# A change to a kernel

A Trainium2 kernel in raw Bass. Each change is traced through the code before it is run; then its result is given, and at the end why.

## The inputs

From the reference program:

~~~python
kernel_name = 'mk_lm_tower_d1_tok_ids512_r4_1aec15'
~~~

The reference program's inputs, by name, type and shape:

~~~text
x: int32 [8, 256]
fside_BSS_pre_trace: float32 [8, 256, 256]
fside_BSS_post_trace: float32 [8, 256, 256]
fside_BSS_attention: float32 [8, 256, 256]
L0_tok_latent_pre_weight: float32 [1, 256, 256]
L0_tok_latent_post_weight: float32 [1, 256, 256]
L0_tok_latent_pre_tau_s: float32 [1, 256, 256]
L0_tok_latent_post_tau_s: float32 [1, 256, 256]
L0_tok_v_w: float32 [128, 256]
L0_tok_v_b: float32 [128]
L0_attn_W_qkvb: float32 [1544, 128]
L0_attn_W_o: float32 [128, 512]
L0_attn_ln_g: float32 [128]
L0_attn_ln_b: float32 [128]
L0_ffn_and_w1: float32 [160, 160]
L0_ffn_and_b1: float32 [160]
L0_ffn_and_w2: float32 [160, 160]
L0_ffn_and_b2: float32 [160]
L0_ffn_or_w1: float32 [160, 160]
L0_ffn_or_b1: float32 [160]
L0_ffn_or_w2: float32 [160, 160]
L0_ffn_or_b2: float32 [160]
L0_ffn_xor_w1: float32 [160, 160]
L0_ffn_xor_b1: float32 [160]
L0_ffn_xor_w2: float32 [160, 160]
L0_ffn_xor_b2: float32 [160]
~~~

## The kernel

This version passes the check below. Parts that the changes do not touch are left out, as marked.

~~~python
from contextlib import ExitStack
import numpy as np
import concourse.bass as bass
from concourse import mybir
F32 = mybir.dt.float32
BF16 = mybir.dt.bfloat16
I32 = mybir.dt.int32
ALU = mybir.AluOpType
ACT = mybir.ActivationFunctionType
AX_X = mybir.AxisListType.X
P = 128
STEPS = 8
NEUR = 256
E = 128
HEADS, DH = 8, 64
NT = STEPS * NEUR // P
NPT = P // STEPS
HALVES = NEUR // P
SB = 2
CH = STEPS // SB
FEAT = 2 * 2 * DH
XW = 2 * DH + 2
QW = 4
NQ = P // 32
COMP = 2 * HEADS * STEPS + 3 * HEADS
OFF_SUM, OFF_BETA = 2 * HEADS * STEPS, 2 * HEADS * STEPS + 2 * HEADS
GE = 160
SPLIT = 3
FLAG0 = 5 * SPLIT
ROWS = FLAG0 + 3 * SPLIT * SPLIT
OPS = 3
GIN = OPS * ROWS
HC = GE + 1
DT = 0.001
EPS = 1e-5
ROUND = 12582912.0
C_ID, C_M16, C_M4, C_CAUS, C_RAMP, C_IOTA, C_PART = 0, 128, 144, 148, 212, 276, 292
C_ALL = 294
PAIRS = NT // 2
GROUPS = NT // 4
DVE_ADDS = (0, 2)
TWO_PAIRS = 50
def av(t, off, *dims, parts=P, p0=0):
    a = t[:]
    step = a.ap[0][0]
    return bass.AP(a.tensor, a.offset + p0 * step + off, [[step, parts]] + [list(d) for d in dims])
def build(nc, spk_rows, spk_cols, pre, post, att, wpre, wpost, tpre, tpost, vwT, vb, wqkvT, woT, lng, lnb,
          w1, consts, out):
    ctx = ExitStack()
    with ctx:
        def sb(name, shape, dt=F32):
            return ctx.enter_context(nc.sbuf_tensor(name, shape, dt))
        def sem(name):
            return ctx.enter_context(nc.semaphore(name))
        cst = sb("cst", [P, C_ALL])
        X = sb("X", [P, 2, 2 * HEADS * XW])
# ... lines 57 to 64 left out
        F = sb("F", [P, 2, 2 * HEADS * FEAT])
        FT = sb("FT", [P, HEADS, 2, 2, P])
# ... lines 67 to 78 left out
        hT = sb("hT", [P, 2, 512])
        h_st = sb("h_st", [P, 2, 512])
        x_st = sb("x_st", [P, 2, 512])
        hb_tok = sb("hb_tok", [P, NT * E])
        x_tok = sb("x_tok", [P, NT * E])
        xT = sb("xT", [P, NT * E])
        stat = sb("stat", [P, 4, 6])
        mv = sb("mv", [P, 2, 4, 2])
        veps = sb("veps", [P, 2, 4])
# ... lines 88 to 104 left out
        wt = sb("wt", [P, 2, 2, HEADS * STEPS])
        wexp = X[:].rearrange("p u w -> p (u w)")[:, 0:4 * HEADS * P].rearrange("p (w u h t) -> p w u h t", w=2, u=2,
                                                                               h=HEADS)
        F_flat = F[:].rearrange("p u w -> p (u w)")
        vs = F_flat[:, 0:2048].rearrange("p (w u n) -> p w u n", w=2, u=2)
        oT = F_flat[:, 2048:4096].rearrange("p (w u c t) -> p w u c t", w=2, u=2, c=4)
        junk = F_flat[:, 4096:4096 + 4 * HC].rearrange("p (n e) -> p n e", e=HC)
        z_all = FT_flat[:, 0:NT * E]
        h2_all = FT_flat[:, NT * E:2 * NT * E]
        xa = sb("xa", [P, 2 * E])
        xn = sb("xn", [P, 2 * E])
        bits = sb("bits", [P, 2 * 64])
        top = sb("top", [P, 8])
        rem = sb("rem", [P, 8])
        nib = sb("nib", [P, 2, 4])
        flag = sb("flag", [P, 2, 3])
        Ub = sb("Ub", [P, 2, ROWS], BF16)
        om = sb("om", [P, 2, OPS])
        no = sb("no", [P, 2, OPS])
        U = sb("U", [P, 2, 2, OPS, ROWS], BF16)
        UT = sb("UT", [GIN, 2, 2, P], BF16)
        ident_b = sb("ident_b", [P, P], BF16)
        w2c = sb("w2c", [P, 2, HC])
        w1b = sb("w1b", [GIN, 3 * HC], BF16)
        w1s = sb("w1s", [GIN, 3 * HC])
        opm = sb("opm", [P, 4, 3])
        anyop = sb("anyop", [P, 4])
        act2 = sb("act2", [P, 4])
        y = sb("y", [P, 8])
        res = sb("res", [P, 8])
        hot = sb("hot", [P, 8 * 16])
        comp_d = nc.dram_tensor("comp_scratch", (NT * P, COMP), F32, kind="Internal").ap()
        w_d = nc.dram_tensor("w_scratch", (NT * P, HEADS * STEPS), F32, kind="Internal").ap()
        pqk = ctx.enter_context(nc.psum_tensor("pqk", [P, 1024], F32))
        pv = ctx.enter_context(nc.psum_tensor("pv", [P, 512], F32))
        ptr = ctx.enter_context(nc.psum_tensor("ptr", [P, 2, 512], F32))
        pgr = ctx.enter_context(nc.psum_tensor("pgr", [P, 2, 512], F32))
        pms = ctx.enter_context(nc.psum_tensor("pms", [P, 512], F32))
        ident = cst[:, C_ID:C_ID + P]
        pback = [pms, pv]
        phid = [pqk[:, 0:512], pqk[:, 512:1024]]
        s_cst, s_tau, s_wgt, s_spk, s_w = (sem(n) for n in (
            "consts_in", "taus_in", "latent_weights_in", "spikes_in", "weights_in"))
        s_trace = [sem(f"trace_in{k}") for k in range(CH)]
        s_exp = sem("latent_exp_done")
        s_lat = sem("latents_ready")
        s_dve = sem("vector_step")
        s_prod, s_pre, s_dpost = sem("pool_products"), sem("pre_trace_ready"), sem("post_trace_decayed")
        s_anew, s_atr, s_aev = sem("attention_new"), sem("attention_transposed"), sem("attention_evacuated")
        s_hmm, s_hev, s_htr, s_htok = sem("h_product"), sem("h_evacuated"), sem("h_transposed"), sem("h_in_tokens")
        s_var, s_rstd, s_hb = sem("variance_ready"), sem("rstd_ready"), sem("h_plus_bias_ready")
        s_x, s_xtr, s_xT = sem("x_ready"), sem("x_transposed"), sem("xT_ready")
        s_xs, s_qk, s_v = sem("x_staged"), sem("qk_product"), sem("v_product")
        s_relu, s_bev = sem("relu_done"), sem("beta_evacuated")
        s_f, s_ftr, s_fev = sem("features_ready"), sem("features_transposed"), sem("features_evacuated")
        s_gram, s_comp = sem("gram_ready"), sem("blocks_ready")
        s_cout = [sem("blocks_stored0"), sem("blocks_stored1")]
        s_cused, s_idb = sem("blocks_read"), sem("identity_rounded")
        s_w2 = sem("second_layer_evacuated")
        s_split, s_w1 = sem("weight_split_step"), sem("weights_split")
        s_scale, s_gstep, s_gn = sem("solve_scales_ready"), sem("pool_solve_step"), sem("gn_ready")
        s_cin, s_wc, s_wout = sem("blocks_loaded"), sem("mix_weights_solved"), sem("mix_weights_stored")
        s_wt = [sem("mix_weights_loaded0"), sem("mix_weights_loaded1")]
        s_xv = [sem("x_loaded0"), sem("x_loaded1")]
        s_vp, s_vev = sem("values_projected"), sem("values_evacuated")
        s_wexp = sem("mix_weights_expanded")
        s_oT, s_oTs, s_y, s_xa = sem("out_product"), sem("out_evacuated"), sem("wo_product"), sem("residual_added")
        s_bvar, s_brstd = sem("back_variance"), sem("back_rstd")
        s_u, s_ut, s_uts = sem("mlp_in_ready"), sem("mlp_in_transposed"), sem("mlp_in_evacuated")
        s_hid, s_mlp = sem("hidden_ready"), sem("hidden_used")
        s_hot, s_res, s_out = sem("one_hot_added"), sem("result_ready"), sem("result_stored")
        s_settled = sem("wait_carried")
        block = ctx.enter_context(nc.Block())
        def settled(eng):
            eng.sem_inc(s_settled, 1)
        def store_tile(eng, t):
            eng.dma_start(out[:, t * NPT:(t + 1) * NPT, :].rearrange("t i e -> i t e"),
                          z_all[:, t * E:(t + 1) * E]).then_inc(s_out, 16)
        @block.sync
        def _(sp):
            for credit_of, n in ((s_anew, 4), (s_atr, 2), (s_aev, 2), (s_v, 2),
                                 (s_relu, 1), (s_bev, 1), (s_f, 32), (s_ftr, 16), (s_fev, 2), (s_comp, 2),
                                 (s_cout[0], 16), (s_cout[1], 16),
                                 (s_oT, 3), (s_y, 3), (s_oTs, 2), (s_wexp, 3), (s_xa, 2), (s_hid, 3), (s_vev, 1), (s_u, 1), (s_ut, 2),
                                 (s_uts, 2), (s_mlp, 2)):
                sp.sem_inc(credit_of, n)
            sp.dma_start(lat[:, 2, :], tpre.rearrange("(f p) j -> p f j", p=P)).then_inc(s_tau, 16)
            sp.dma_start(lat[:, 3, :], tpost.rearrange("(f p) j -> p f j", p=P)).then_inc(s_tau, 16)
            sp.dma_start(lat[:, 0, :], wpre.rearrange("(f p) j -> p f j", p=P)).then_inc(s_wgt, 16)
            sp.dma_start(lat[:, 1, :], wpost.rearrange("(f p) j -> p f j", p=P)).then_inc(s_wgt, 16)
            with sp.Fori(0, HALVES) as hf:
                for k in range(CH):
                    sp.wait_ge(s_anew, hf * CH + k + 1)
                    settled(sp)
                    for n, src in enumerate((pre, post, att)):
                        sp.dma_start(trace[k][n].rearrange("p (b j) -> p b j", b=SB),
                                     src[SB * k:SB * k + SB, bass.ds(hf * P, P), :].rearrange("b p j -> p b j")
                                     ).then_inc(s_trace[k], 16)
            def store_blocks(t, u):
                sp.wait_ge(s_comp, t + (1 + 2))
                settled(sp)
                sp.wait_ge(s_bev, t + (1 + 1))
                settled(sp)
                sp.dma_start(comp_d[bass.ds(t * P, P), :], comp[:, u, :]).then_inc(s_cout[u], 16)
            def by_neuron(dram, hf):
                return dram[hf * (NT * P // 2):(hf + 1) * (NT * P // 2), :].rearrange("(p s) c -> p (s c)", s=STEPS)
            def store_tiles(t0, t1):
                with sp.Fori(0, (t1 - t0) // 2) as m:
                    for u in range(2):
                        store_blocks(m * 2 + (t0 + u), u)
            def load_half(hf):
                for u in range(2):
                    sp.wait_ge(s_cout[u], hf * 64 + (64 + 16))
                if hf:
                    sp.wait_ge(s_cused, hf)
                sp.dma_start(cc[:], by_neuron(comp_d, hf)).then_inc(s_cin, 16)
            def store_mix_weights(hf):
                sp.wait_ge(s_wc, hf + 1)
                sp.dma_start(by_neuron(w_d, hf), wc[:]).then_inc(s_wout, 16)
                sp.wait_ge(s_wout, 16 * (hf + 1))
            def load_weights(p, w):
                sp.wait_ge(s_wexp, p * 2 + 1)
                settled(sp)
                for u in range(2):
                    sp.dma_start(wt[:, w, u, :], w_d[bass.ds((p * 2 + u) * P, P), :]).then_inc(s_wt[w], 16)
            def load_x(p, w):
                if p >= 2:
                    sp.wait_ge(s_vp, 2 * (p - 1))
                sp.dma_start(xv[:, w].rearrange("p u t -> p (u t)"),
                             av(xT, p * 2 * P, [1, 2 * P])).then_inc(s_xv[w], 16)
            def store(b):
                sp.wait_ge(s_res, b + 1)
                for t in range(4 * b, 4 * b + (2 if b == PAIRS // 2 - 1 else 4)):
                    store_tile(sp, t)
            store_tiles(0, NT // 2)
            load_half(0)
            store_tiles(NT // 2, NT - 2)
            store_mix_weights(0)
            for p in range(2):
                load_weights(p, p)
                load_x(p, p)
            store_blocks(NT - 2, 0)
            store_blocks(NT - 1, 1)
            load_half(1)
            for p in range(2, PAIRS):
                if p == PAIRS // 2:
                    store_mix_weights(1)
                load_weights(p, p % 2)
                load_x(p, p % 2)
                if p == PAIRS - 2:
                    store(0)
            for b in range(1, PAIRS // 2):
                store(b)
            sp.wait_ge(s_out, 16 * NT)
        @block.gpsimd
        def _(pool):
            pool.dma_start(spk_i, spk_rows.partition_broadcast(P)).then_inc(s_spk, 16)
            pool.dma_start(col_i[:], spk_cols.rearrange("(f p) b -> p f b", p=P)).then_inc(s_spk, 16)
            pool.dma_start(cst[:], consts).then_inc(s_cst, 16)
            pool.wait_ge(s_lat, 1)
            def decay(c, between=None):
                hf, k = divmod(c, CH)
                u = c % 2
                pool.wait_ge(s_trace[k], hf * 48 + 48)
                if c >= 2:
                    pool.wait_ge(s_anew, c + 3)
                nc.gpsimd.tensor_tensor(dec_post[u].rearrange("p (b j) -> p b j", b=SB),
                                        trace[k][1].rearrange("p (b j) -> p b j", b=SB),
                                        av(lat, hf * NEUR + 3 * 512, [0, SB], [1, NEUR]),
                                        ALU.mult).then_inc(s_dpost, 1)
                nc.gpsimd.tensor_tensor(new_pre[u].rearrange("p (b j) -> p b j", b=SB),
                                        trace[k][0].rearrange("p (b j) -> p b j", b=SB),
                                        av(lat, hf * NEUR + 2 * 512, [0, SB], [1, NEUR]), ALU.mult)
                nc.gpsimd.tensor_tensor(inc_pre[u].rearrange("p (b j) -> p b j", b=SB),
                                        av(spk_f, SB * k * NEUR, [NEUR, SB], [1, NEUR]),
                                        av(lat, hf * NEUR, [0, SB], [1, NEUR]), ALU.mult).then_inc(s_prod, 1)
                if between:
                    between()
                if c not in DVE_ADDS:
                    pool.wait_ge(s_prod, c + 1)
                    nc.gpsimd.tensor_tensor(new_pre[u], new_pre[u], inc_pre[u], ALU.add).then_inc(s_pre, 1)
            def h_rstd(g):
                pool.wait_ge(s_var, g + 1)
                nc.gpsimd.tensor_tensor(rstd[:, g % 2, :], veps[:, g % 2, :], mhalf[:], ALU.pow).then_inc(s_rstd, 1)
            def h_bias(g):
                nc.gpsimd.tensor_tensor(av(hb_tok, g * 512, [E, 4], [1, E]),
                                        h_st[:, g % 2, :].rearrange("p (t e) -> p t e", e=E),
                                        av(bet, 0, [0, 4], [1, E]), ALU.add).then_inc(s_hb, 1)
            for c in range(2 * CH - 2):
                decay(c)
            decay(2 * CH - 2, lambda: h_rstd(0))
            decay(2 * CH - 1)
            pool.wait_ge(s_w, 16 * 7)
            h_bias(0)
            for g in range(1, GROUPS):
                h_rstd(g)
                h_bias(g)
            for n in range(SPLIT - 1):
                nc.gpsimd.tensor_copy(w1b[:], w1s[:]).then_inc(s_split, 1)
                pool.wait_ge(s_split, 3 * n + 1)
                nc.gpsimd.tensor_tensor(w1b[:], w1b[:], av(cst, C_PART + n, [0, 3 * HC], parts=GIN),
                                        ALU.mult).then_inc(s_split, 1)
                pool.wait_ge(s_split, 3 * n + 2)
                nc.gpsimd.tensor_tensor(w1s[:], w1s[:], w1b[:], ALU.subtract).then_inc(s_split, 1)
                pool.wait_ge(s_split, 3 * n + 3)
            nc.gpsimd.tensor_copy(w1b[:], w1s[:]).then_inc(s_w1, 1)
            def form_gn(hf):
                pool.wait_ge(s_scale, hf + 1)
                gv = gn[:].rearrange("p (t h s) -> p t h s", t=STEPS, h=HEADS)
                nc.gpsimd.tensor_tensor(gv, av(cc, 0, [1, STEPS], [16, HEADS], [COMP, STEPS]),
                                        av(rsum, 0, [0, STEPS], [2, HEADS], [2 * HEADS, STEPS]),
                                        ALU.mult).then_inc(s_gstep, 1)
                pool.wait_ge(s_gstep, hf + 1)
                nc.gpsimd.tensor_tensor(gv, gv, av(bk, 0, [HEADS, STEPS], [1, HEADS], [0, STEPS]),
                                        ALU.mult).then_inc(s_gn, 1)
            def expand(p, w, u):
                if u == 0:
                    pool.wait_ge(s_wt[w], (p - w) * 16 + 32)
                    pool.wait_ge(s_oT, p * 2 + 1)
                nc.gpsimd.tensor_tensor(wexp[:, w, u].rearrange("p h (i t) -> p h i t", t=STEPS),
                                        av(wt, (2 * w + u) * 64, [STEPS, HEADS], [0, NPT], [1, STEPS]),
                                        av(cst, C_M16, [0, HEADS], [1, NPT], [0, STEPS]),
                                        ALU.mult).then_inc(s_wexp, 1)
            def power(p, n):
                pool.wait_ge(s_bvar, p * 2 + (n + 1))
                nc.gpsimd.tensor_tensor(rstd[:, n, 0:2], veps[:, n, 0:2], mhalf[:, 0:2], ALU.pow).then_inc(s_brstd, 1)
            def serve(p, w, between=None):
                power(p, 0)
                power(p, 1)
                if between is not None:
                    form_gn(between)
                expand(p + 2, w, 0)
                expand(p + 2, w, 1)
            def add_h2(b):
                pool.wait_ge(s_hot, b + 1)
                settled(pool)
                zb = av(z_all, b * 4 * E, [1, 4 * E])
                nc.gpsimd.tensor_tensor(zb, zb, av(h2_all, b * 4 * E, [1, 4 * E]), ALU.add).then_inc(s_res, 1)
            form_gn(0)
            pool.wait_ge(s_f, 32 + 16 * NT)
            for p in range(2):
                expand(p, p, 0)
                expand(p, p, 1)
            serve(0, 0, between=1)
            serve(1, 1)
            with pool.Fori(0, PAIRS // 2 - 2) as m:
                for w in range(2):
                    serve(m * 2 + (w + 2), w)
                add_h2(m)
            for p in range(PAIRS - 2, PAIRS):
                power(p, 0)
                power(p, 1)
            add_h2(PAIRS // 2 - 2)
        @block.scalar
        def _(act):
            act.wait_ge(s_tau, 32)
            nc.scalar.activation(lat[:, 2:4, :], lat[:, 2:4, :], ACT.Exp, scale=-1.0).then_inc(s_exp, 1)
            act.wait_ge(s_exp, 1)
            nc.scalar.activation(lat[:, 2:4, :], lat[:, 2:4, :], ACT.Exp, scale=-DT).then_inc(s_exp, 1)
            act.wait_ge(s_wgt, 32)
            nc.scalar.activation(lat[:, 0:2, :], lat[:, 0:2, :], ACT.Exp).then_inc(s_exp, 1)
            act.dma_start(vw[:], vwT.rearrange("(c p) e -> p c e", p=P)).then_inc(s_w, 16)
            act.dma_start(vbias[:], vb).then_inc(s_w, 16)
            act.dma_start(wqkv[:], wqkvT).then_inc(s_w, 16)
            act.dma_start(wo[:], woT.rearrange("(c p) e -> p c e", p=P)).then_inc(s_w, 16)
            act.dma_start(gam[:], lng.partition_broadcast(P)).then_inc(s_w, 16)
            act.dma_start(bet[:], lnb.partition_broadcast(P)).then_inc(s_w, 16)
            act.dma_start(w1s[:], w1).then_inc(s_w, 16)
            def evacuate_attention(c):
                hf, k = divmod(c, CH)
                act.wait_ge(s_atr, c + (1 + 2))
                for b in range(SB):
                    last = nc.scalar.activation(
                        av(attT, hf * (P * STEPS) + SB * k + b, [NEUR * STEPS, 2], [STEPS, P]),
                        ptr[:, c % 2, b * NEUR:(b + 1) * NEUR].rearrange("p (c i) -> p c i", c=2), ACT.Copy)
                last.then_inc(s_aev, 1)
            def evacuate_h(g):
                act.wait_ge(s_hmm, g + 1)
                if g >= 2:
                    act.wait_ge(s_htr, g - 1)
                nc.scalar.activation(hT[:, g % 2, :], pgr[:, g % 2, :], ACT.Identity,
                                     bias=vbias[:]).then_inc(s_hev, 1)
            def keep_x(g):
                act.wait_ge(s_x, g + 1)
                nc.scalar.activation(av(x_tok, g * 512, [1, 512]), x_st[:, g % 2, :], ACT.Copy)
                act.wait_ge(s_xtr, g + 1)
                nc.scalar.activation(av(xT, g * 512, [1, 512]), pms[:], ACT.Copy).then_inc(s_xT, 1)
                act.wait_ge(s_xT, g + 1)
            def stage(t, u):
                act.wait_ge(s_v, t + 1)
                nc.scalar.activation(xs[:, u, :], av(xT, t * P, [1, P]), ACT.Copy).then_inc(s_xs, 1)
            def evacuate_qkv(t, u):
                xv = X[:, u, :].rearrange("p (j w) -> p j w", w=XW)
                qk = pqk[:].rearrange("p (j d) -> p j d", d=DH)
                act.wait_ge(s_qk, t + 1)
                act.wait_ge(s_f, t * 16 + 16)
                for first, sign in ((2, 1.0), (2 + DH, -1.0)):
                    for js in (slice(0, HEADS), slice(HEADS, 2 * HEADS)):
                        nc.scalar.activation(xv[:, js, first:first + DH], qk[:, js], ACT.Relu, scale=sign)
                        yield
                nc.scalar.activation(xv[:, :, 0:2], qk[:, :, DH - 2:DH], ACT.Relu, scale=-1.0).then_inc(s_relu, 1)
                yield
                act.wait_ge(s_v, t + (1 + 2))
                act.wait_ge(s_cout[u], (t - u) * 8 + 16)
                nc.scalar.activation(comp[:, u, OFF_BETA:COMP], pms[:, 0:HEADS], ACT.Exp,
                                     scale=-1.0).then_inc(s_bev, 1)
                yield
            def evacuate_tile(t, u, last=False):
                qkv = evacuate_qkv(t + 1, 1 - u)
                evacuate_features(t, heads=range(1))
                some(qkv, 2)
                evacuate_features(t, qkv, range(1, 4))
                evacuate_features(t, heads=range(4, 5))
                if not last:
                    stage(t + 2, u)
                evacuate_features(t, heads=range(5, 7))
                some(qkv, 1)
                evacuate_features(t, heads=range(7, HEADS))
            def evacuate_features(t, between=iter(()), heads=range(HEADS)):
                for h in heads:
                    act.wait_ge(s_ftr, t * 8 + (16 + h + 1))
                    nc.scalar.activation(FT[:, h].rearrange("p r q t -> p (r q t)"), ptr[:, h % 2, :],
                                         ACT.Copy).then_inc(s_fev, 1)
                    next(between, None)
            def some(steps, n):
                for _ in range(n):
                    next(steps)
            for c in range(CH):
                evacuate_attention(c)
            act.wait_ge(s_w, 16 * 7)
            evacuate_h(0)
            evacuate_attention(CH)
            evacuate_h(1)
            evacuate_attention(CH + 1)
            keep_x(0)
            stage(0, 0)
            stage(1, 1)
            evacuate_attention(CH + 2)
            qkv = evacuate_qkv(0, 0)
            some(qkv, 5)
            evacuate_attention(CH + 3)
            keep_x(1)
            qkv_1 = evacuate_qkv(1, 1)
            some(qkv_1, 2)
            evacuate_h(2)
            some(qkv, 1)
            some(qkv_1, 1)
            evacuate_features(0, qkv_1, range(2))
            stage(2, 0)
            evacuate_features(0, heads=range(2, 4))
            evacuate_h(3)
            evacuate_features(0, heads=range(4, 6))
            some(qkv_1, 1)
            evacuate_features(0, heads=range(6, HEADS))
            keep_x(2)
            qkv = evacuate_qkv(2, 0)
            evacuate_features(1, qkv, range(5))
            evacuate_features(1, heads=range(5, 6))
            some(qkv, 1)
            stage(3, 1)
            evacuate_features(1, heads=range(6, 7))
            keep_x(3)
            evacuate_features(1, heads=range(7, HEADS))
            with act.Fori(0, NT // 2 - 2) as m:
                t0 = m * 2
                for u in range(2):
                    evacuate_tile(t0 + (u + 2), u)
            evacuate_tile(NT - 2, 0, last=True)
            evacuate_features(NT - 1)
            def evacuate_out(p, w):
                for u in range(2):
                    act.wait_ge(s_oT, p * 2 + (u + 1 + 3))
                    act.wait_ge(s_y, p * 2 + 1)
                    nc.scalar.activation(oT[:, w, u].rearrange("p c t -> p (c t)"), ptr[:, u, :],
                                         ACT.Copy).then_inc(s_oTs, 1)
            def evacuate_values(p, w):
                act.wait_ge(s_oT, p * 2 + 1)
                for u in range(2):
                    act.wait_ge(s_vp, p * 2 + (u + 1))
                    nc.scalar.activation(vs[:, w, u, :], pgr[:, u, :], ACT.Copy).then_inc(s_vev, 1)
            def evacuate_mlp_in(p, w):
                act.wait_ge(s_ut, p + (1 + 2))
                act.wait_ge(s_hid, p * 2 + 1)
                nc.scalar.activation(UT[:, w].rearrange("k u t -> k (u t)"), pback[w][0:GIN, 2 * P:4 * P],
                                     ACT.Copy).then_inc(s_uts, 1)
                for u in range(2):
                    act.wait_ge(s_hid, p * 2 + (u + 1 + 3))
                    nc.scalar.activation(w2c[:, u, :], phid[u][:, 2 * HC:3 * HC], ACT.Copy).then_inc(s_w2, 1)
            evacuate_values(0, 0)
            evacuate_out(0, 0)
            evacuate_values(1, 1)
            with act.Fori(0, PAIRS // 2 - 1) as m:
                for w in range(2):
                    evacuate_out(m * 2 + (w + 1), 1 - w)
                    evacuate_values(m * 2 + (w + 2), w)
                    evacuate_mlp_in(m * 2 + w, w)
            evacuate_out(PAIRS - 1, 1)
            evacuate_mlp_in(PAIRS - 2, 0)
            evacuate_mlp_in(PAIRS - 1, 1)
            act.wait_ge(s_res, PAIRS // 2)
            for t in range(NT - 2, NT):
                store_tile(act, t)
        @block.vector
        def _(dve):
            count = [0, 0]
            def step(ins):
                ins.then_inc(s_dve, 1)
                count[1] += 1
                return count[0] + count[1]
            def link(ins, meanwhile=iter(())):
                done = step(ins)
                next(meanwhile, None)
                dve.wait_ge(s_dve, done)
            nc.vector.memset(mhalf[:], -0.5)
            nc.vector.memset(Ub[:], 1.0)
            nc.vector.memset(nn[:], 0.0)
            link(nc.vector.memset(inv[:], 0.0))
            nc.vector.memset(av(inv, 0, [65, STEPS], [8, HEADS]), 1.0)
            dve.wait_ge(s_cst, 16)
            nc.vector.tensor_copy(ident_b[:], ident).then_inc(s_idb, 1)
            dve.wait_ge(s_spk, 32)
            nc.vector.tensor_copy(spk_f, spk_i)
            nc.vector.tensor_scalar(spk_m, spk_i, 0.0, None, ALU.not_equal)
            nc.vector.tensor_copy(col_f[:], col_i[:])
            nc.vector.tensor_scalar(col_m[:], col_i[:], 0.0, None, ALU.not_equal)
            dve.wait_ge(s_exp, 3)
            link(nc.vector.tensor_scalar(lat[:, 0:2, :], lat[:, 0:2, :], DT, None, ALU.mult))
            nc.vector.memset(rstd[:], 0.0).then_inc(s_lat, 1)
            def form_attention(c, between=None):
                hf, k = divmod(c, CH)
                u = c % 2
                def halves(out_, in0, col, in1, in0_fixed=None, op=ALU.add):
                    for b in range(SB):
                        js = slice(b * NEUR, (b + 1) * NEUR)
                        last = nc.vector.scalar_tensor_tensor(
                            out_[:, js], in0_fixed if in0_fixed is not None else in0[:, js],
                            av(col, hf * STEPS + SB * k + b, [1, 1]), in1[:, js], ALU.mult, op)
                    return last
                dve.wait_ge(s_dpost, c + 1)
                link(halves(new_post, None, col_f, dec_post[u], av(lat, hf * NEUR + 512, [1, NEUR])))
                link(nc.vector.tensor_tensor(mix, new_post, spk_m[:, SB * k * NEUR:SB * (k + 1) * NEUR], ALU.mult))
                if c in DVE_ADDS:
                    dve.wait_ge(s_prod, c + 1)
                    link(nc.vector.tensor_tensor(new_pre[u], new_pre[u], inc_pre[u], ALU.add))
                else:
                    dve.wait_ge(s_pre, c + 1 - sum(n < c for n in DVE_ADDS))
                link(halves(mix, new_pre[u], col_m, mix))
                if between:
                    between()
                dve.wait_ge(s_trace[k], hf * 48 + 48)
                link(nc.vector.scalar_tensor_tensor(new_post, mix, 1.0, trace[k][2], ALU.subtract, ALU.mult))
                dve.wait_ge(s_atr, c + 1)
                link(halves(anew[u], new_pre[u], col_m, new_post, op=ALU.subtract))
                nc.vector.tensor_scalar(anew[u], anew[u], -0.5, 1.5, ALU.max, ALU.min).then_inc(s_anew, 1)
            def h_statistics(g):
                u = g % 2
                dve.wait_ge(s_htr, g + 1)
                if g >= 2:
                    dve.wait_ge(s_hb, g - 1)
                nc.vector.tensor_copy(h_st[:, u, :], pms[:])
                for t in range(4):
                    last = nc.vector.bn_stats(stat[:, t, :], pms[:, t * E:(t + 1) * E])
                last.then_inc(s_htok, 1)
                dve.wait_ge(s_htok, g + 1)
                for t in range(4):
                    last = nc.vector.bn_aggr(mv[:, u, t, :], stat[:, t, :])
                link(last)
                nc.vector.tensor_scalar(veps[:, u, :], mv[:, u, :, 1], EPS, None, ALU.add).then_inc(s_var, 1)
            def h_normalise(g):
                u = g % 2
                dve.wait_ge(s_rstd, g + 1)
                if g >= 2:
                    dve.wait_ge(s_xT, g - 1)
                for t in range(4):
                    last = nc.vector.tensor_scalar(x_st[:, u, t * E:(t + 1) * E], h_st[:, u, t * E:(t + 1) * E],
                                                   mv[:, u, t, 0:1], rstd[:, u, t:t + 1], ALU.subtract, ALU.mult)
                last.then_inc(s_x, 1)
            for c in range(CH + 1):
                form_attention(c)
            form_attention(CH + 1, lambda: h_statistics(0))
            h_normalise(0)
            form_attention(CH + 2)
            h_statistics(1)
            form_attention(CH + 3)
            h_normalise(1)
            def features(t, u, js=range(2 * HEADS)):
                dve.wait_ge(s_relu, t + (1 + 1))
                dve.wait_ge(s_ftr, t * 8 + 8)
                dve.wait_ge(s_cout[u], (t - u) * 8 + 16)
                for j in js:
                    base = u * 2 * HEADS * XW + j * XW
                    nc.vector.scalar_tensor_tensor(
                        F[:, u, j * FEAT:(j + 1) * FEAT].rearrange("p (r d) -> p r d", r=2),
                        av(X, base + 2, [0, 2], [1, 2 * DH]), 1.0, av(X, base, [1, 2], [1, 2 * DH]),
                        ALU.mult, ALU.mult,
                        accum_out=comp[:, u, OFF_SUM + j:OFF_SUM + j + 1]).then_inc(s_f, 1)
            def blocks(t, u):
                dve.wait_ge(s_comp, t + 2)
                dve.wait_ge(s_gram, t + 1)
                link(nc.vector.tensor_tensor(gmask[:].rearrange("p (j i t) -> p j i t", i=QW, t=STEPS),
                                             pgr[:, u, :].rearrange("p (j i t) -> p j i t", i=QW, t=STEPS),
                                             av(cst, C_M4, [0, 2 * HEADS], [1, QW], [0, STEPS]), ALU.mult))
                nc.vector.tensor_reduce(comp[:, u, 0:OFF_SUM].rearrange("p (j t) -> p j t", t=STEPS),
                                        av(gmask, 0, [32, 2 * HEADS], [1, STEPS], [STEPS, QW]), AX_X,
                                        ALU.add).then_inc(s_comp, 1)
            T3 = STEPS * HEADS
            def solve_setup(hf):
                if hf:
                    dve.wait_ge(s_wc, hf)
                dve.wait_ge(s_cin, hf * 16 + 16)
                ccv = cc[:].rearrange("p (s c) -> p s c", c=COMP)
                nc.vector.reciprocal(rsum[:], ccv[:, :, OFF_SUM:OFF_BETA])
                link(nc.vector.tensor_scalar(beta[:], ccv[:, :, OFF_BETA:COMP], 1.0, None, ALU.add))
                rk = av(rsum, 0, [0, STEPS], [2, HEADS], [2 * HEADS, STEPS])
                an_v = an[:].rearrange("p (t h s) -> p t h s", t=STEPS, h=HEADS)
                link(nc.vector.reciprocal(beta[:], beta[:]))
                nc.vector.tensor_tensor(bk[:], beta[:], av(rsum, 0, [2 * HEADS, STEPS], [2, HEADS]),
                                        ALU.mult).then_inc(s_scale, 1)
                link(nc.vector.tensor_tensor(an_v, av(cc, 8, [1, STEPS], [16, HEADS], [COMP, STEPS]), rk, ALU.mult))
                link(nc.vector.tensor_tensor(an_v, an_v, av(rsum, 1, [2 * HEADS, STEPS], [2, HEADS], [0, STEPS]),
                                             ALU.mult))
# ... lines 626 to 633 left out
            def products(b, coef, t, n):
                return nc.vector.tensor_tensor(av(prod, b * 512, [n * n, HEADS], [n, n], [1, n]),
                                               av(inv, 0, [8, HEADS], [1, n], [T3, n]),
                                               av(coef, t * T3, [8, HEADS], [0, n], [1, n]), ALU.mult)
            def row(dst, b, t, n, negate):
                return nc.vector.tensor_reduce(av(dst, t * T3, [8, HEADS], [1, n]),
                                               av(prod, b * 512, [n * n, HEADS], [n, n], [1, n]), AX_X, ALU.add,
                                               negate=negate)
            def solve_rows(t):
                products(0, gn, t, t)
                link(products(1, an, t - 1, t))
                row(inv, 0, t, t, True)
                link(row(nn, 1, t - 1, t, False))
            def solve_end(hf):
                if hf:
                    dve.wait_ge(s_wout, 16 * hf)
                link(products(1, an, STEPS - 1, STEPS))
                link(row(nn, 1, STEPS - 1, STEPS, False))
                link(nc.vector.tensor_tensor(nn[:].rearrange("p (a u) -> p a u", u=STEPS),
                                             nn[:].rearrange("p (a u) -> p a u", u=STEPS),
                                             av(den, 0, [1, STEPS * HEADS], [0, STEPS]), ALU.mult))
                nc.vector.tensor_tensor(wc[:].rearrange("p (u h t) -> p u h t", u=STEPS, h=HEADS),
                                        av(nn, 0, [1, STEPS], [8, HEADS], [T3, STEPS]),
                                        av(beta, 0, [HEADS, STEPS], [1, HEADS], [0, STEPS]),
                                        ALU.mult).then_inc(s_wc, 1)
            def looped(passes, links):
                assert count[1] - before == links, count[1] - before
                count[:] = [0, before + passes * links]
            HT = NT // 2
# ... lines 663 to 693 left out
            def w2v(t):
                return t.rearrange("p (u e) -> p u e", u=2)
            def stats(src, n, meanwhile):
                for u in range(2):
                    last = nc.vector.bn_stats(stat[:, u, :], src[:, u * E:(u + 1) * E])
                link(last, meanwhile if n else iter(()))
                settled(dve)
                for u in range(2):
                    last = nc.vector.bn_aggr(mv[:, n, u, :], stat[:, u, :])
                link(last, meanwhile if n else iter(()))
                nc.vector.tensor_scalar(veps[:, n, 0:2], mv[:, n, 0:2, 1], EPS, None, ALU.add).then_inc(s_bvar, 1)
            def second_layer(p, w):
                dve.wait_ge(s_mlp, p * 2 + 2)
                for u in range(2):
                    dve.wait_ge(s_w2, p * 2 + (u + 1))
                    for r in range(2):
                        n = u * 2 + r
                        last = nc.vector.scalar_tensor_tensor(
                            junk[:, n, :], phid[u][:, r * HC:(r + 1) * HC], 0.0, w2c[:, u, :], ALU.max, ALU.mult,
                            accum_out=y[:, w * 4 + n:w * 4 + n + 1])
                        if r:
                            last.then_inc(s_mlp, 1)
                        yield
# ... lines 717 to 757 left out
            def some(steps, n):
                for _ in range(n):
                    next(steps, None)
            def put(col, n, src):
                stride = 5 if col < FLAG0 else 3
                return nc.vector.tensor_copy(av(Ub, col, [ROWS, 2], [stride, SPLIT], [1, n]), src)
# ... lines 764 to 824 left out
            def back(p, w, batch=iter(())):
                def others():
                    yield from second_layer(p - 1, 1 - w)
                    yield from batch
                two_norms(p, w, others())
# ... lines 830 to 850 left out
        def _(pe):
            mm, tr = nc.tensor.matmul, nc.tensor.transpose
            pe.wait_ge(s_cst, 16)
            def transpose_attention(c):
                pe.wait_ge(s_anew, c + (1 + 4))
                pe.wait_ge(s_aev, c + 1)
                for n in range(4):
                    last = tr(ptr[:, c % 2, n * P:(n + 1) * P], anew[c % 2][:, n * P:(n + 1) * P], ident)
                last.then_inc(s_atr, 1)
            def h_product(g):
                pe.wait_ge(s_aev, 2 + CH * (1 + g // 2))
                if g >= 2:
                    pe.wait_ge(s_hev, g - 1)
                for c in range(2):
                    last = mm(pgr[:, g % 2, :], vw[:, c, :], av(attT, g * 512 + c * NEUR * STEPS, [1, 512]),
                              start=(c == 0), stop=(c == 1))
                last.then_inc(s_hmm, 1)
            def h_transpose(g, betas=0):
                pe.wait_ge(s_hev, g + 1)
                if g:
                    pe.wait_ge(s_xT, g)
                if betas:
                    pe.wait_ge(s_bev, betas + 1)
                for t in range(4):
                    last = tr(pms[:, t * P:(t + 1) * P], hT[:, g % 2, t * P:(t + 1) * P], ident)
                last.then_inc(s_htr, 1)
            def x_transpose(g, betas=0):
                pe.wait_ge(s_x, g + 1)
                if betas:
                    pe.wait_ge(s_bev, betas + 1)
                for t in range(4):
                    last = tr(pms[:, t * P:(t + 1) * P], x_st[:, g % 2, t * P:(t + 1) * P], ident)
                last.then_inc(s_xtr, 1)
            def project_qk(t, u):
                pe.wait_ge(s_xs, t + 1)
                pe.wait_ge(s_relu, t + 1)
                for n in range(2):
                    last = mm(pqk[:, n * 512:(n + 1) * 512], xs[:, u, :], wqkv[:, n * 512:(n + 1) * 512],
                              start=True, stop=True)
                last.then_inc(s_qk, 1)
            def project_beta(t, u):
                pe.wait_ge(s_bev, t + 1)
                mm(pms[:, 0:HEADS], xs[:, u, :], wqkv[:, 1536:1544], start=True, stop=True).then_inc(s_v, 1)
            def gram(t, u, h):
                pe.wait_ge(s_fev, t * 8 + (h + 1 + 2))
                if h == 0:
                    pe.wait_ge(s_comp, t + 1)
                for g in range(NQ):
                    for r in range(2):
                        last = mm(pgr[32 * g:32 * g + 32, u, h * 64:(h + 1) * 64], FT[:, h, r, 0, 32 * g:32 * g + 32],
                                  av(FT, h * 512 + r * 256 + 32 * g, [P, 2], [1, 32]), start=(r == 0), stop=(r == 1))
                if h == HEADS - 1:
                    last.then_inc(s_gram, 1)
            def transpose_head(t, u, h):
                pe.wait_ge(s_f, t * 16 + (32 + 2 * h + 2))
                pe.wait_ge(s_fev, t * 8 + (h + 1))
                for r in range(2):
                    for q in range(2):
                        src = (2 * h + q) * FEAT + r * 2 * DH
                        last = tr(ptr[:, h % 2, (2 * r + q) * P:(2 * r + q + 1) * P], F[:, u, src:src + P], ident)
                last.then_inc(s_ftr, 1)
            def head(t, u, h):
                transpose_head(t, u, h)
                gram(t, u, h - 1)
            def front(t, u):
                transpose_head(t, u, 0)
                project_qk(t + 1, 1 - u)
                project_beta(t + 1, 1 - u)
                gram(t - 1, 1 - u, HEADS - 1)
                for h in range(1, HEADS):
                    head(t, u, h)
            for c in range(CH):
                transpose_attention(c)
            pe.wait_ge(s_w, 16 * 7)
            h_product(0)
            h_transpose(0)
            transpose_attention(CH)
            h_product(1)
            transpose_attention(CH + 1)
            x_transpose(0)
            h_transpose(1)
            transpose_attention(CH + 2)
            project_qk(0, 0)
            transpose_attention(CH + 3)
            x_transpose(1)
            project_qk(1, 1)
            h_product(2)
            transpose_head(0, 0, 0)
            pe.wait_ge(s_xT, 2)
            project_beta(0, 0)
            h_transpose(2, 1)
            for h in range(1, HEADS):
                head(0, 0, h)
                if h == 2:
                    h_product(3)
                if h == 5:
                    pe.wait_ge(s_htok, 3)
                    project_beta(1, 1)
                if h == 7:
                    x_transpose(2, 2)
            transpose_head(1, 1, 0)
            project_qk(2, 0)
            gram(0, 0, HEADS - 1)
            for h in range(1, HEADS):
                head(1, 1, h)
                if h == 1:
                    h_transpose(3)
                if h == 4:
                    pe.wait_ge(s_htok, 4)
                    project_beta(2, 0)
                if h == 6:
                    x_transpose(3, 3)
            pe.wait_ge(s_xT, GROUPS)
            with pe.Fori(0, NT // 2 - 2) as m:
                for u in range(2):
                    front(m * 2 + (u + 2), u)
            front(NT - 2, 0)
            transpose_head(NT - 1, 1, 0)
            gram(NT - 2, 0, HEADS - 1)
            for h in range(1, HEADS):
                head(NT - 1, 1, h)
            gram(NT - 1, 1, HEADS - 1)
            def project_values(p, w):
                pe.wait_ge(s_xv[w], (p - w) * 8 + 16)
                for u in range(2):
                    pe.wait_ge(s_vev, p * 2 + u)
                    mm(pgr[:, u, :], xv[:, w, u, :], wqkv[:, 1024:1536], start=True, stop=True).then_inc(s_vp, 1)
            def mix_values(p, w):
                for u in range(2):
                    pe.wait_ge(s_wexp, p * 2 + (u + 1 + 3))
                    pe.wait_ge(s_vev, p * 2 + (u + 1 + 1))
                    pe.wait_ge(s_oTs, p * 2 + (u + 1))
                    for h in range(HEADS):
                        p0 = DH * (h % 2)
                        last = mm(ptr[p0:p0 + DH, u, (h // 2) * P:(h // 2 + 1) * P],
                                  vs[:, w, u, h * DH:(h + 1) * DH], wexp[:, w, u, h, :], start=True, stop=True)
                    last.then_inc(s_oT, 1)
                pe.wait_ge(s_xa, p + 1)
                pe.wait_ge(s_uts, p + 1)
                for u in range(2):
                    pe.wait_ge(s_oTs, p * 2 + (u + 1 + 2))
                    for c in range(4):
                        last = mm(pback[w][:, u * P:(u + 1) * P], oT[:, w, u, c, :], wo[:, c, :], start=(c == 0),
                                  stop=(c == 3))
                    last.then_inc(s_y, 1)
            def first_layer(p, w):
                pe.wait_ge(s_u, p + 2)
                for u in range(2):
                    last = mm(pback[w][0:GIN, (2 + u) * P:(3 + u) * P], U[:, w, u].rearrange("p o k -> p (o k)"),
                              ident_b[:], start=True, stop=True)
                last.then_inc(s_ut, 1)
                pe.wait_ge(s_uts, p + (1 + 2))
                for u in range(2):
                    pe.wait_ge(s_mlp, p * 2 + (u + 1))
                    mm(phid[u][:, 0:3 * HC], UT[:, w, u, :], w1b[:], start=True, stop=True).then_inc(s_hid, 1)
            pe.wait_ge(s_idb, 1)
            pe.wait_ge(s_w1, 1)
            pe.wait_ge(s_xv[0], 16)
            for u in range(2):
# ... lines 1010 to 1021 left out
def weight_part():
    return np.concatenate([np.repeat(np.arange(SPLIT), 5), np.tile(np.repeat(np.arange(SPLIT), 3), SPLIT)])
def constants():
# ... lines 1025 to 1031 left out
    for n in range(SPLIT - 1):
        c[0:GIN, C_PART + n] = np.tile(weight_part(), OPS) > n
    c[:, C_RAMP:C_RAMP + 64] = np.tile(16 - np.arange(16), 4)
    c[:, C_IOTA:C_IOTA + 16] = np.arange(16)
    return c
def kernel(**inputs):
# ... lines 1038 to 1051 left out
    w1 = np.concatenate([np.tile(w1[:, 0:5], (1, SPLIT, 1, 1)), np.tile(w1[:, 5:8], (1, SPLIT * SPLIT, 1, 1))], 1)
# ... lines 1053 to 1063 left out
    args = [nc.dram_tensor(k, v.shape, mybir.dt.from_np(v.dtype), kind="ExternalInput").ap()
            for k, v in arrays.items()]
    out = nc.dram_tensor("out", (STEPS, NEUR, E), F32, kind="ExternalOutput").ap()
# ... lines 1067 to 1069 left out
~~~

## The check

Each version is built for the chip and then run in the instruction-level simulator with its race detector on. The run must end, and the outputs must be finite and agree with the reference within bounds. A version can fail by a data race, a semaphore race, a deadlock, NaN or inf, wrong values, a read of memory that it has not written, or a refusal by the build. The simulator fills memory that was never written with NaN and refuses most reads of bytes that still belong to an earlier tile.

## Change 1, to the kernel above

~~~diff
--- before.py
+++ after.py
@@ -151,7 +151,8 @@
         s_dve = sem("vector_step")
         s_prod, s_pre, s_dpost = sem("pool_products"), sem("pre_trace_ready"), sem("post_trace_decayed")
         s_anew, s_atr, s_aev = sem("attention_new"), sem("attention_transposed"), sem("attention_evacuated")
-        s_hmm, s_hev, s_htr, s_htok = sem("h_product"), sem("h_evacuated"), sem("h_transposed"), sem("h_in_tokens")
+        s_hmm, s_hev, s_htr, s_htok = sem("h_product"), sem("h_evacuated"), sem("h_transposed"), sem("h_statistics_taken")
+        s_hst = sem("h_in_tokens")
         s_var, s_rstd, s_hb = sem("variance_ready"), sem("rstd_ready"), sem("h_plus_bias_ready")
         s_x, s_xtr, s_xT = sem("x_ready"), sem("x_transposed"), sem("xT_ready")
         s_xs, s_qk, s_v = sem("x_staged"), sem("qk_product"), sem("v_product")
@@ -287,6 +288,7 @@
                 pool.wait_ge(s_var, g + 1)
                 nc.gpsimd.tensor_tensor(rstd[:, g % 2, :], veps[:, g % 2, :], mhalf[:], ALU.pow).then_inc(s_rstd, 1)
             def h_bias(g):
+                pool.wait_ge(s_hst, g + 1)
                 nc.gpsimd.tensor_tensor(av(hb_tok, g * 512, [E, 4], [1, E]),
                                         h_st[:, g % 2, :].rearrange("p (t e) -> p t e", e=E),
                                         av(bet, 0, [0, 4], [1, E]), ALU.add).then_inc(s_hb, 1)
@@ -384,6 +386,12 @@
                     act.wait_ge(s_htr, g - 1)
                 nc.scalar.activation(hT[:, g % 2, :], pgr[:, g % 2, :], ACT.Identity,
                                      bias=vbias[:]).then_inc(s_hev, 1)
+            def keep_h(g):
+                act.wait_ge(s_htr, g + 1)
+                if g >= 2:
+                    act.wait_ge(s_hb, g - 1)
+                    act.wait_ge(s_x, g - 1)
+                nc.scalar.activation(h_st[:, g % 2, :], pms[:], ACT.Copy).then_inc(s_hst, 1)
             def keep_x(g):
                 act.wait_ge(s_x, g + 1)
                 nc.scalar.activation(av(x_tok, g * 512, [1, 512]), x_st[:, g % 2, :], ACT.Copy)
@@ -433,12 +441,14 @@
                 evacuate_attention(c)
             act.wait_ge(s_w, 16 * 7)
             evacuate_h(0)
+            keep_h(0)
             evacuate_attention(CH)
             evacuate_h(1)
             evacuate_attention(CH + 1)
             keep_x(0)
             stage(0, 0)
             stage(1, 1)
+            keep_h(1)
             evacuate_attention(CH + 2)
             qkv = evacuate_qkv(0, 0)
             some(qkv, 5)
@@ -449,7 +459,9 @@
             evacuate_h(2)
             some(qkv, 1)
             some(qkv_1, 1)
-            evacuate_features(0, qkv_1, range(2))
+            evacuate_features(0, qkv_1, range(1))
+            keep_h(2)
+            evacuate_features(0, qkv_1, range(1, 2))
             stage(2, 0)
             evacuate_features(0, heads=range(2, 4))
             evacuate_h(3)
@@ -458,7 +470,9 @@
             evacuate_features(0, heads=range(6, HEADS))
             keep_x(2)
             qkv = evacuate_qkv(2, 0)
-            evacuate_features(1, qkv, range(5))
+            evacuate_features(1, qkv, range(2))
+            keep_h(3)
+            evacuate_features(1, qkv, range(2, 5))
             evacuate_features(1, heads=range(5, 6))
             some(qkv, 1)
             stage(3, 1)
@@ -559,9 +573,6 @@
             def h_statistics(g):
                 u = g % 2
                 dve.wait_ge(s_htr, g + 1)
-                if g >= 2:
-                    dve.wait_ge(s_hb, g - 1)
-                nc.vector.tensor_copy(h_st[:, u, :], pms[:])
                 for t in range(4):
                     last = nc.vector.bn_stats(stat[:, t, :], pms[:, t * E:(t + 1) * E])
                 last.then_inc(s_htok, 1)
@@ -573,6 +584,7 @@
             def h_normalise(g):
                 u = g % 2
                 dve.wait_ge(s_rstd, g + 1)
+                dve.wait_ge(s_hst, g + 1)
                 if g >= 2:
                     dve.wait_ge(s_xT, g - 1)
                 for t in range(4):
@@ -945,6 +957,7 @@
                     h_product(3)
                 if h == 5:
                     pe.wait_ge(s_htok, 3)
+                    pe.wait_ge(s_hst, 3)
                     project_beta(1, 1)
                 if h == 7:
                     x_transpose(2, 2)
@@ -957,6 +970,7 @@
                     h_transpose(3)
                 if h == 4:
                     pe.wait_ge(s_htok, 4)
+                    pe.wait_ge(s_hst, 4)
                     project_beta(2, 0)
                 if h == 6:
                     x_transpose(3, 3)
~~~

### Trace

1. Hunks in order.
- Semaphores: `s_htok` gets a new label, `s_hst` is new and has no starting credit.
- Pool `h_bias(g)`: adds `wait_ge(s_hst, g + 1)` before reading `h_st[:, g % 2]`.
- ACT `keep_h(g)`, new: waits `s_htr >= g+1`, for g >= 2 also `s_hb >= g-1` and `s_x >= g-1`; copies `pms[:]` (PSUM) to `h_st[:, g % 2, :]`; increments `s_hst`.
- ACT order: `keep_h(0)` after `evacuate_h(0)`, `keep_h(1)` after `stage(1, 1)`, `keep_h(2)` and `keep_h(3)` inside split `evacuate_features` calls.
- DVE `h_statistics`: loses the `s_hb` wait and the `tensor_copy` from `pms`.
- DVE `h_normalise`: adds `wait_ge(s_hst, g + 1)`.
- PE: `s_hst >= 3` before `project_beta(1, 1)`, `s_hst >= 4` before `project_beta(2, 0)`.

2. Operands and space. `pms` is `[P, 512]` F32, 2048 bytes per partition, one bank; `h_st[:, u, :]` is `[P, 512]` F32 in SBUF. ScalarE reads PSUM and writes SBUF, so the copy is legal. No new tensor. One more semaphore on about seventy stays under the 256 on the core, of which some are reserved.

3. First write of the bytes. `keep_h(g)` reads `pms` after `s_htr >= g+1`, which `h_transpose(g)` raises on the last of four transposes covering columns 0..511. The Trainium skill, page "PSUM — Partial Sum Buffer", states that matmuls start and complete in program order, so all four have landed. `h_st` slot g % 2 is read by `h_normalise(g)` and `h_bias(g)`, both now behind `s_hst >= g+1`, attached to the copy itself. Read-after-write is covered.

4. Overwriting `h_st`. g = 0, 1 write fresh slots. g = 2 overwrites slot 0: readers are `h_bias(0)` (`s_hb` = 1) and `h_normalise(0)` (`s_x` = 1, on the last of four DVE instructions); the waits are 1 and 1. g = 3 overwrites slot 1 with waits 2 and 2. The removed `s_hb` wait has moved to the new writer, and the `s_x` wait covers the DVE reads of `h_normalise`.

5. PE overwriting `pms` after the new read.
- g = 0: next writer `x_transpose(0)` waits `s_x >= 1`; `h_normalise(0)` waits `s_hst >= 1` first.
- g = 1: `x_transpose(1)` waits `s_x >= 2`, behind `s_hst >= 2`.
- g = 2: `project_beta(1, 1)` writes `pms[:, 0:8]` after the new `s_hst >= 3`.
- g = 3: `project_beta(2, 0)` after `s_hst >= 4`.
Every later PE write follows the copy's completion.

6. Split calls. `evacuate_features(0, qkv_1, range(1))` plus `range(1, 2)` calls `next` twice, as `range(2)` did; `range(2)` plus `range(2, 5)` calls it five times. Counts of `s_fev`, `s_relu`, `s_bev` are unchanged.

7. Can the new waits form a cycle?
- g = 0: ACT `evacuate_h(0)` gives `s_hev` = 1; PE `h_transpose(0)` follows `h_product(0)` directly and gives `s_htr` = 1. `keep_h(0)` proceeds without DVE.
- g = 1: `h_transpose(1)` needs `s_hev >= 2` and `s_xT >= 1`; `evacuate_h(1)` and `keep_x(0)` stand before `keep_h(1)` on ACT. `keep_x(0)` needs `s_x` = 1, which needs `s_hst` = 1 and `h_rstd(0)`, both available.
- g = 2: `h_transpose(2, 1)` needs `s_hev >= 3`, `s_xT >= 2`, `s_bev >= 2`. `evacuate_h(2)`, `keep_x(1)` and `some(qkv, 1)` (sixth step, the beta Exp, credit 1 plus 1) all precede `keep_h(2)`. On PE it precedes `head(0, 0, 1)`. `s_hb >= 1`: `h_bias(0)` needs only `s_w` and `s_hst` = 1.
- g = 3: ACT has evacuated heads 0, 1 of tile 1; `s_fev` = 2 + 8 + 2 = 12. PE reaches `h_transpose(3)` after `head(1, 1, 1)`, whose `gram(1, 1, 0)` needs `s_fev >= 8 + 3 = 11`. Met. It needs `s_hev >= 4` and `s_xT >= 3`; `evacuate_h(3)` and `keep_x(2)` are earlier on ACT. `s_hb >= 2` needs `h_rstd(1)` and `s_hst` = 2, both long done.
The DVE calls for g = 2, 3 lie in lines left out, so their placement is not judged. On the printed lines no cycle appears. Each `s_hst` value comes from one increment on one engine, so no wait is ambiguous.

8. The two readers of the `pms` bank. Before the change, all reads of the transposed h came from DVE: `tensor_copy` then four `bn_stats`. Now:
- ACT: `act.wait_ge(s_htr, g + 1)`, then `activation(h_st[...], pms[:], ACT.Copy)`.
- DVE: `dve.wait_ge(s_htr, g + 1)`, then `bn_stats(stat[:, t, :], pms[:, t * E:(t + 1) * E])`, t = 0..3.
Both cover 128 partitions of the same bank and are released by the same increment. Does any line order them?
- `h_statistics` waits on `s_htr`, then on its own `s_htok` and `s_dve`. The `s_hst` wait on DVE sits in `h_normalise`, after the statistics.
- `keep_h` waits on `s_htr`, `s_hb`, `s_x` of group g-2; never on `s_htok` or `s_var`.

9. Is there an indirect chain for g = 0? `h_statistics(0)` runs inside `form_attention(5)`, after waits on `s_dpost`, `s_pre` and `s_dve`, and earlier `s_atr >= 5` from `form_attention(4)`, which with credit 2 means `transpose_attention(2)`, before `h_product(0)`. None of these passes through `keep_h(0)`. In the other direction, `keep_h(0)` follows `evacuate_h(0)`, which depends on `s_hmm` = 1 and thus on `s_anew` from `form_attention(3)`, earlier than the statistics. Neither access precedes the other.

10. For g = 1: the latest DVE wait before `h_statistics(1)` is `s_atr >= 7` in `form_attention(6)`, that is `transpose_attention(4)`, then `s_htr >= 2`. PE raised that after `s_xT >= 1` from `keep_x(0)`, earlier than `keep_h(1)`. ACT's `keep_h(1)` knows DVE only up to `s_x` = 1. Unordered again, and here both engines can be parked on `s_htr >= 2` together.

11. Do two reads matter? The same PSUM page states that any two different engines on one bank and quadrant at once raise `PSUM_COLLISION`, ScalarE read with VectorE read included, whether the columns overlap or not, and that colliding readers mostly get wrong data. Its rule is to guard by bank and quadrant. Two earlier kinds of ACT read of `pms` were guarded: `keep_x(g)` follows `s_xtr`, behind `s_x`, behind the statistics; the beta Exp follows `project_beta`, behind `s_htok`. The new read lacks such a chain.

12. Weighing. Data hazards on `h_st`, PE overwrites of `pms`, semaphore counts and the printed wait graph close. The one open fault is the missing order between `keep_h(g)` on ScalarE and `bn_stats` on VectorE on the `pms` bank, first at g = 0; the missing edge exists on every schedule. The Trainium skill does not say whether the simulator's detector reports a read against a read, which leaves room for a pass. The forecast is a PSUM bank conflict reported as a data race.

Verdict before the run: it fails with a data race (chance of passing: 35 in 100).

### Result

The version failed with a data race.

~~~text
PsumBankConflict: PSUM bank conflict (core 0): DVE READ(pms) and the earlier Activation READ(pms) both use PSUM bank 7, partitions 0-31, and nothing orders them: the earlier instruction is Activation instruction #20 and engine DVE is only synchronized with Activation instructions through #19.
Prior Instruction I-539 : ACT Activation wait:S[h_transposed]>=1 out=[dt.float32@h_st_set:[[1024, 128], [1, 512]]] in=[dt.float32@pms_set:[[512, 128], [1, 512]], 0, 1, 0] func=ActivationFunctionType.Copy  update:S[h_in_tokens]++1
Current Instruction I-1089 : DVE BNStats wait:S[h_transposed]>=1 out=[dt.float32@stat_set:[[24, 128], [1, 6]]] in=[dt.float32@pms_set:[[512, 128], [1, 128]]] 
~~~

## Trying a fix

Steps 8 and 9 found this fault: Activation instruction #20 is `keep_h(0)` and the DVE `BNStats` is `h_statistics(0)`, both released by `h_transposed`>=1 onto bank 7. A wait on `s_hst` before `bn_stats` orders each pair, for every g.

~~~diff
--- before.py
+++ after.py
@@ -574,4 +574,5 @@
                 u = g % 2
                 dve.wait_ge(s_htr, g + 1)
+                dve.wait_ge(s_hst, g + 1)
                 for t in range(4):
                     last = nc.vector.bn_stats(stat[:, t, :], pms[:, t * E:(t + 1) * E])
~~~

DVE now reads `pms` only after the ScalarE copy completes, in all four groups. The new risk is a deadlock. Every event that `keep_h(g)` and the ACT work before it need comes no later than `h_transpose(g)` on PE or from earlier groups, and `h_statistics(g)` already waited for that transpose, so no cycle closes. The `s_hst` increments stay on one engine. Left-out DVE lines that relied on the removed `s_hb` wait remain the main doubt. Chance of passing: 86 in 100.

The patched version passed the check.

The pass confirms the added `s_hst` wait and shows no deadlock; the patched version was not run on a chip. It cures the fault and keeps the copy on ScalarE. It gives up the overlap of the two reads, so the statistics wait for ACT to reach `keep_h(g)`. The older `s_hst` wait in `h_normalise` could go, being met already. "in all four groups" rests, for g = 2 and 3, on calls in left-out lines.

## Why change 1 failed

The rule that decides the case is the one in step 11: two engines on one PSUM bank and quadrant must be ordered, read against read included. Before the change the copy and `bn_stats` both ran on DVE, so no second engine read the transposed h. On a chip the harm comes when the two reads overlap: the same page gives status 1004 for the collision. That overlap is not run on a chip.

The trace in hindsight. Steps 8 and 9 decided it, and step 11 supplied the rule. Step 2 holds in "about seventy": the printed lines declare 73 semaphores before the change, 74 with `s_hst`. The recounts of `s_fev` = 12 against 11 needed and of `s_atr >= 5` hold. Step 11 puts the beta Exp "behind `s_htok`"; for `project_beta(0, 0)` the printed wait is `s_xT >= 2`, which still follows the statistics through `s_x`. For g = 2 and 3, steps 7 and 11 rested on DVE calls in left-out lines. Step 7 is wrong that `h_bias(0)` needs only `s_w` and `s_hst` = 1: on Pool it also stands behind `h_rstd(0)` and `decay(7)`, which need `s_var` = 1 from `h_statistics(0)` and `s_anew >= 10` from `form_attention(5)`; both come earlier and close no cycle. In step 10 the `s_atr >= 7` wait is only the latest one on another engine: the `link` after it still waits on `s_dve`, which adds no order with ACT. The result settles the doubt of step 12: the detector reports a read against a read. The message names only the pair at g = 0; the unordered pair at g = 1 from step 10 rests on the code. In the patched version the wait stands in `h_statistics` and orders that pair too.

To carry over. When a read of a PSUM bank moves to another engine, list every access, read or write, that another engine still makes to the same bank and quadrant, and find a semaphore chain between each and the moved read: two engines released by the same producer semaphore are not ordered by it, and read against read in one bank and quadrant collides when the two overlap in time.
